# A change to a kernel

A Trainium2 kernel in raw Bass. Each change is traced through the code before it is run; then its result is given, and at the end why.

## The inputs

From the reference program:

~~~python
kernel_name = 'mk_early_fusion_d1_tok_img768_r4_b605f3'
~~~

The reference program's inputs, by name, type and shape:

~~~text
x: float32 [32, 3, 96, 96]
txt: float32 [32, 128, 192]
L0_tok_ln_gamma: float32 [3840]
L0_tok_ln_beta: float32 [3840]
L0_tok_W: float32 [192, 3840]
L0_tok_b: float32 [192]
L0_attn_w_key: float32 [512, 192]
L0_attn_w_value: float32 [512, 192]
L0_attn_w_query: float32 [512, 192]
L0_attn_w_gate: float32 [8, 192]
L0_attn_w_out: float32 [192, 512]
L0_ffn_norm_w: float32 [192]
L0_ffn_router_w: float32 [8, 192]
L0_ffn_gate_w: float32 [8, 384, 192]
L0_ffn_up_w: float32 [8, 384, 192]
L0_ffn_down_w: float32 [8, 192, 384]
~~~

## The kernel

This version passes the check below. Parts that the changes do not touch are left out, as marked.

~~~python
import itertools
from contextlib import ExitStack
import concourse.bass as bass
from concourse import mybir
ALU = mybir.AluOpType
ACT = mybir.ActivationFunctionType
AX = mybir.AxisListType
F32 = mybir.dt.float32
F32R = mybir.dt.float32r
BF16 = mybir.dt.bfloat16
I32 = mybir.dt.int32
U32 = mybir.dt.uint32
P = 128
B = 32
D = 192
DH = 96
GRID = 6
NPATCH = GRID * GRID
CH = 3
PARTS = 5
PFEAT = 16 * 16 * PARTS * CH
SEQ = 164
TQ = 4
# ... lines 24 to 30 stand in the diff
NH = 8
DK = 64
SPAD = CHUNKS * CHUNK
NE = 8
DE = 384
FC = DE // P
REGION = TILES * P + P
SLOTS = TILES * 2 + NE - 1
TAB = SLOTS + 2
D1 = P
D2 = D - P
LN_EPS = 1e-5
RMS_EPS = 1e-6
DECAY = 0.95
WRITE = 0.1
C_KEY, C_TOK = 0, CHUNKS
# ... lines 47 to 49 left out
C_SLOT = C_EXP + NE
C_DEST = C_SLOT + TAB
C_PAD = C_DEST + TILES
C_EPS = C_PAD + 2
C_SEL = C_EPS + 2
C_PICK = C_SEL + TQ
C_ONE = C_PICK + CHUNK
C_ALL = C_ONE + 2
WCOLS = 30
# ... lines 59 to 67 stand in the diff
UNITS = DOWN_UNITS + 3 * NE
# ... lines 69 to 75 stand in the diff
    def __init__(self, eng, sem):
        self.eng, self.sem, self.base, self.n = eng, sem, 0, 0
    def mark(self, ins):
        self.n += 1
        return ins.then_inc(self.sem, 1)
    def wait(self):
        self.eng.wait_ge(self.sem, self.base + self.n)
    def wait_apart(self):
        self.wait()
        self.eng.nop(nofuse=True)
    def link(self, ins):
        self.mark(ins)
        self.wait()
def build(nc, pixels, bands, text, W, bias, attn_w, par, norm_w, router_w, gu_w, down_w, consts, out):
    with ExitStack() as ctx:
# ... lines 91 to 100 left out
        def sb(name, shape, dt=F32):
            n = 4 if dt != BF16 else 2
            for s in shape[1:]:
                n *= s
            return at(name, shape, dt, room(n))
        def sem(name):
            return ctx.enter_context(nc.semaphore(name))
# ... lines 108 to 115 left out
        wkT = aw[0:DH, 0:1024].rearrange("p (m f) -> p m f", m=2)
        wvT = aw[0:DH, 1024:2048].rearrange("p (m f) -> p m f", m=2)
# ... lines 118 to 121 left out
        x0T = at("x0T", [DH, 2, SPAD], F32, r_gh + 15872)
        sqjunk = at("sqjunk", [P, CH, 16, 32], BF16, r_gh + 17280 + 1536)
        k0T, v0T = (at(n, [P, 4, SPAD], F32, r_gh + 17280 + 2816 * i) for i, n in enumerate(("k0T", "v0T")))
        r_wd = r_w + NE * 3 * 2 * DE * 4
        wa = at("wa", [P, NE * 3 * 2 * DE], F32R, r_w)
        wa5 = wa[:].rearrange("p (e r w f) -> p e r w f", e=NE, r=3, w=2)
        wd = at("wd", [P, NE * FC * 2 * D], F32R, r_wd)
        wd4 = wd[:].rearrange("p (g h d) -> p g h d", h=2, d=D)
        ring = [at(f"ring{i}", [P, DE], F32, r_gh + 18688 + 1536 * i) for i in range(RING)]
# ... lines 131 to 135 left out
        keysT = at("keysT", [DH, 2, CHUNKS, P], F32, r_kv)
        valsT = at("valsT", [DH, 2, CHUNKS, P], F32, r_kv + 2 * CHUNKS * P * 4)
# ... lines 138 to 159 left out
        wts = sb("wts", [P, TILES * 2])
        esum = sb("esum", [P, TILES])
# ... lines 162 to 164 left out
        cst = sb("cst", [P, C_ALL])
        ident = sb("ident", [P, P])
# ... lines 167 to 170 left out
        onesf = sb("onesf", [P, P])
        qpar = sb("qpar", [P, Q_ALL])
# ... lines 173 to 179 stand in the diff
        gpick = sb("gpick", [P, CHUNKS, CHUNK])
        gsum = sb("gsum", [P, CHUNKS])
        kgate = sb("kgate", [P, CHUNKS])
        sc = sb("sc", [P, 3, 12])
# ... lines 184 to 186 left out
        stats = sb("stats", [P, 9, 6])
        mvt = sb("mvt", [P, TILES, 2])
        lt = sb("lt", [P, 6, TILES])
        std1, rstd1, den1, a1, b1, aD = (lt[:, k, :] for k in range(6))
# ... lines 191 to 193 left out
        rs = sb("rs", [P, CHUNKS, 2, 4])
# ... lines 195 to 198 left out
        top8 = sb("top8", [P, CHUNKS * 4 * 8])
# ... lines 200 to 215 left out
        ydram = nc.dram_tensor("ydram", [2 * TOKENS + 4 * P, D], F32, kind="Internal").ap()
        bank = [ctx.enter_context(nc.psum_tensor(f"bank{i}", [P, 512], F32)) for i in range(5)]
        pair = ctx.enter_context(nc.psum_tensor("pair", [P, 1024], F32))
# ... lines 219 to 227 left out
        s_rawd, s_rawm = sem("raw_down_in"), [sem(f"raw_main_in{e}") for e in range(NE)]
        s_rawr = [sem(f"raw_rest_in{i}") for i in range(RING)]
# ... lines 230 to 235 left out
        s_sq = sem("squares")
        s_pat, s_patout, s_pv, s_psd = sem("patch_mm"), sem("patch_read"), sem("patch_var"), sem("patch_std")
        s_ptok = sem("patch_tokens")
        s_v0, s_sd0, s_x0n, s_x0t, s_x0T = (sem(n) for n in ("var0", "std0", "x0_norm", "x0T_mm", "x0T_out"))
        s_wqc, s_rw8, s_h1, s_zpad = sem("queries_centred"), sem("router_in"), sem("text_normed"), sem("pads_zeroed")
        s_rsel, s_pick, s_head = sem("selection_ready"), sem("selection_mm"), sem("selection_out")
        s_k0, s_k0out, s_k0head, s_v0head = (sem(n) for n in ("projection_mm", "projection_out", "key_head_out", "value_head_out"))
        s_kv, s_kvout, s_vvout, s_g8, s_g8out, s_gs, s_kgr = (sem(n) for n in (
            "kv_mm", "keys_out", "vals_out", "gate_mm", "gate_out", "gate_picked", "gate_ready"))
        s_v1, s_sd1, s_r1 = sem("var1"), sem("std1"), sem("rstd1")
        s_t, s_xT = sem("xT_mm"), sem("xT_out")
# ... lines 247 to 253 left out
        s_hi, s_lo, s_cnt = sem("expert_high"), sem("expert_low"), sem("counts_ready")
# ... lines 255 to 259 left out
        s_ht, s_hth, s_htl, s_dn, s_y = (sem(n) for n in (
            "hiddenT_mm", "hiddenT_high", "hiddenT_low", "down_mm", "y_ready"))
# ... lines 262 to 269 stand in the diff
        def seat(h):
            return NH // 2 * (h % 2) + h // 2
        def wcol(dr):
            return 6 * (dr + 1) + (0, 0, 3, 6)[dr + 1]
        def pipeline(eng, step, parts, ahead, peel=0):
# ... lines 275 to 281 left out
            with eng.Fori(0, n) as i:
                for b in range(2):
# ... lines 284 to 289 stand in the diff
            return 32 * (c // XBUF)
        def unit(n):
# ... lines 292 to 309 stand in the diff
                sp.dma_start(wraw[:, 15 * i:15 * i + 15, :], W[:, 15 * i:15 * i + 15, :]).then_inc(s_wraw[i], 16)
            for i in range(2):
                sp.dma_start(imgT[:, 2 * i:2 * i + 2], pixels[:, 2 * i:2 * i + 2]).then_inc(s_img[i], 16)
            for i in range(2):
                sp.dma_start(band[i][:], bands[:, i]).then_inc(s_band[i], 16)
            sp.dma_start(imgT[:, 4:6], pixels[:, 4:6]).then_inc(s_img[2], 16)
            sp.dma_start(hres3[:, PTILES:TILES, :], text).then_inc(s_txt, 16)
            sp.wait_ge(s_wprep, 1)
            sp.wait_ge(s_row, 1)
            for q in range(TQ):
                sp.dma_start(x0[32 * q:32 * q + 32, :], text[32 * q]).then_inc(s_x0, 16)
            sp.dma_start(imgT[:, 6:8], pixels[:, 6:8]).then_inc(s_img[3], 16)
            sp.dma_start(aw[:], attn_w).then_inc(s_attw, 16)
# ... lines 323 to 331 stand in the diff
            for r in range(2 * NE):
                if r >= RING:
                    sp.wait_ge(s_lo, DOWN_UNITS + 3 * ((r - RING) // 2) + (r - RING) % 2 + 2)
                for half in range(2):
                    sp.dma_start(ring[r % RING][64 * half:64 * half + 64, :], gu_w[P:D, r // 2, r % 2]).then_inc(s_rawr[r % RING], 16)
            sp.dma_start(disp[NE * REGION:NE * REGION + P, :], zrow[:]).then_inc(s_zf, 16)
# ... lines 338 to 347 left out
            def load_slot(s, b, first=False):
# ... lines 349 to 351 left out
                row = sp.value_load(tab[0:1, 0, bass.ds(s, 1)], min_val=0, max_val=NE * REGION)
# ... lines 353 to 356 left out
            with sp.Fori(0, SLOTS // 2 - 1) as i:
                for b in range(2):
                    load_slot(2 * i + 2 + b, b)
            if SLOTS % 2:
# ... lines 361 to 367 stand in the diff
                sp.wait_ge(s_out[side], 16 * 2 * -(-TILES // GROUP))
        @block.scalar
        def _(act):
            steps = Steps(act, s_act)
            act.dma_start(qpar[:], par).then_inc(s_par, 16)
            act.dma_start(cst[:], consts).then_inc(s_cst, 16)
# ... lines 374 to 388 left out
                square(sqjunk[:, :, 0:8, 0:16], band[i % 2][:, :, 8:16, 16 * j + 8:16 * j + 24], 12 * j + 3 * i + 2)
                square(sqjunk[:, :, 0:8, 0:16], band[(i + 1) % 2][:, :, 0:8, 16 * j + 8:16 * j + 24], 12 * j + 3 * i + 3)
# ... lines 391 to 408 stand in the diff
                act.wait_ge(s_pv, p + 1)
                nc.scalar.activation(sd2[:, p:p + 1], sd2[:, 16 + p:17 + p], ACT.Sqrt).then_inc(s_psd, 1)
# ... lines 411 to 414 left out
                if 0 < p < 5:
                    add_norm(p - 1)
                if p == 4:
# ... lines 418 to 439 stand in the diff
                    act.wait_ge(s_nu, c - 1)
# ... lines 441 to 451 stand in the diff
                if c >= 2:
                    act.wait_ge(s_nu, c - 1)
                nc.scalar.activation(crow[c % 2][:], bank[7][:, D:D + XC], ACT.Copy,
                                     scale=kgate[:, c:c + 1]).then_inc(s_rows, 1)
                nc.scalar.copy(arow[c % 2][:], bank[7][:, 0:D]).then_inc(s_rows, 1)
# ... lines 457 to 460 left out
            def std2(c):
# ... lines 462 to 464 left out
                nc.scalar.activation(sq[:, 1, 0:nt(c)], v, ACT.Sqrt, scale=1.0 + RMS_EPS,
                                     bias=cst[:, C_EPS + 1:C_EPS + 2]).then_inc(s_sd2, 1)
            def norm2(c):
# ... lines 468 to 475 left out
                for j in range(n):
                    nc.scalar.activation(xfd[c % XBUF][:, j, 0:D], hres3[:, 4 * c + j, :], ACT.Identity,
                                         scale=rs[:, c, 1, j:j + 1], bias=bb[:, c, 1, j:j + 1]).then_inc(s_xf, 1)
            def add_norm2(c):
                for j in range(nt(c)):
# ... lines 481 to 502 stand in the diff
            for c in range(CHUNKS):
                if c + 1 < CHUNKS:
                    xT_out(c + 1, 0)
# ... lines 506 to 519 left out
                std2(c)
                if c == 0:
# ... lines 522 to 527 stand in the diff
                    nc.scalar.copy(xh[b][:], bank[5][:, 0:2 * P]).then_inc(s_xh, 1)
                if "s" in parts:
# ... lines 530 to 534 left out
                if "t" in parts:
# ... lines 536 to 538 left out
                        act.wait_ge(s_y, k - 2)
                    nc.scalar.copy(ylo[o][:], bank[6 + o][:, D:2 * D]).then_inc(s_ylo, 1)
# ... lines 541 to 550 stand in the diff
            pool.memset(onesf[:], 1.0).then_inc(s_pool, 1)
            pool.memset(ident[:], 0.0).then_inc(s_pool, 1)
# ... lines 553 to 583 left out
        def _(pe):
# ... lines 585 to 615 left out
            def project(dst, w, hp, a, b):
                for m in range(2):
                    ins = pe.matmul(dst, w[:, m, P * hp:P * hp + P], x0T[:, m, a:b], start=(m == 0), stop=(m == 1))
                return ins
            def values_of(h, m, which):
# ... lines 621 to 627 stand in the diff
                    pe.wait_ge(s_kvout, 2 * hp + 6)
# ... lines 629 to 635 stand in the diff
                for m in range(2):
                    for o in range(2):
                        ins = pe.matmul(bank[4 + 2 * which + o][0:DH, 192 * m:192 * m + 192].rearrange(
                                            "p (c f) -> p c f", c=3)[:, :, CHUNK * hp:CHUNK * hp + CHUNK],
                                        values_of(2 * hp + o, m, which), (k0T, v0T)[which][64 * o:64 * o + 64, hp, 0:HEAD_S],
# ... lines 641 to 646 stand in the diff
            for m in range(2):
                ins = pe.transpose(bank[2][0:DH, P * m:P * m + P], x0n[:, DH * m:DH * m + DH], ident[:])
            ins.then_inc(s_x0t, 1)
            patch(7)
# ... lines 651 to 659 stand in the diff
            pe.wait_ge(s_k0out, 4)
# ... lines 661 to 701 stand in the diff
                for k in range(4):
                    pe.transpose(bank[7][:, DH * k:DH * k + DH], (keysT, valsT)[k // 2][:, k % 2, c, :], ident[0:DH, 0:DH])
# ... lines 704 to 722 left out
            def ranks(c):
# ... lines 724 to 726 left out
                pe.matmul(o, onesb[:], ecs[:, :, 0:nt(c)], start=False, stop=True).then_inc(s_pf, 1)
            def state(c):
                pe.wait_ge(s_ns, c + 1)
                for m in range(2):
# ... lines 731 to 737 stand in the diff
            rows(0)
# ... lines 739 to 832 left out
        def _(v):
# ... lines 834 to 863 left out
            v.tensor_scalar(rw8[:], rw8[:], rwm[:], None, ALU.subtract).then_inc(s_router, 1)
            st.mark(v.memset(eb[:], 0.0))
            st.link(v.memset(smask[:], 1.0))
            st.mark(v.memset(smask[:, :, 0:1], 0.0))
# ... lines 868 to 873 stand in the diff
            v.memset(x0T[:], 0.0).then_inc(s_zpad, 1)
            st.wait()
# ... lines 876 to 881 left out
            st.link(v.tensor_copy(zrow[:, D + 1:DROW], cst[:, C_PAD:C_PAD + 2]))
            mean, var, q = (sd2[:, 25 + k:26 + k] for k in range(3))
# ... lines 884 to 895 stand in the diff
                                       op0=ALU.mult, op1=ALU.add).then_inc(s_patout, 1)
            def patch_norm(p):
                i, j = p // 3, p % 3
                t, inv = tmp[p % 2], sd2[:, 28 + p % 2:29 + p % 2]
                v.wait_ge(s_patout, p + 1)
                v.wait_ge(s_psd, p + 1)
                st.link(v.reciprocal(inv, sd2[:, p:p + 1]))
                for q4 in range(4):
                    tt = GRID * (3 * (q4 // 2) + i) + 3 * (q4 % 2) + j
                    a, o = 32 * q4, 32 * (tt % TQ)
                    ins = v.scalar_tensor_tensor(out=hres3[o:o + 32, tt // TQ, :], in0=t[a:a + 32, :],
                                                 scalar=inv[a:a + 32, :], in1=constb[a:a + 32, :],
                                                 op0=ALU.mult, op1=ALU.add)
                ins.then_inc(s_ptok, 1)
            def bn1(tiles, at):
                for t in tiles:
                    st.mark(v.bn_stats(stats[:, t - at, :], hres3[:, t, :]))
                st.wait_apart()
                for t in tiles:
# ... lines 915 to 938 stand in the diff
                if 0 < p < 5:
                    scale1(p - 1)
                if p == 4:
# ... lines 942 to 948 left out
                    v.tensor_tensor(wq, wq, wqm[:].unsqueeze(2).to_broadcast([P, 4, D]), ALU.subtract).then_inc(s_wqc, 1)
                if p == 5:
                    v.wait_ge(s_sd0, 1)
                    st.link(v.reciprocal(sx[:, 2:3], sx[:, 0:1]))
                    v.wait_ge(s_v0, 1)
# ... lines 954 to 981 stand in the diff
                                    cst[:, C_PICK:C_PICK + CHUNK].unsqueeze(1).to_broadcast([P, CHUNKS, CHUNK]), ALU.mult))
# ... lines 983 to 990 stand in the diff
                v.wait_ge(s_kv, 3 * NH + NH + g - 1)
                v.tensor_copy(valsT[:, :, 0:3, 64 * g:64 * g + 64],
                              bank[6 + g][0:DH, 0:384].rearrange("p (m c s) -> p m c s", m=2, c=3)).then_inc(s_vvout, 1)
            v.wait_ge(s_kvout, NH + 2)
            v.memset(bank[4][0:DH, 0:2 * XC], 0.0).then_inc(s_st0, 1)
            st.wait()
# ... lines 997 to 1049 left out
            def places(c):
# ... lines 1051 to 1062 left out
                v.scalar_tensor_tensor(out=posu[x][:, 0:2 * n], in0=fi, scalar=float(REGION), in1=rk,
                                       op0=ALU.mult, op1=ALU.add).then_inc(s_pos, 1)
            def scale2(c):
                n = nt(c)
                v.wait_ge(s_sd2, c + 1)
                st.link(v.reciprocal(rs[:, c, :, 0:n], sq[:, :, 0:n]))
                st.mark(v.tensor_scalar(a2[:, c, 0:n], rs[:, c, 0, 0:n], 1.0, None, ALU.add))
# ... lines 1070 to 1091 stand in the diff
                    low(n)
                residual(c)
# ... lines 1094 to 1122 left out
            st.link(v.tensor_tensor(slotf[:, 1, :], slotf[:, 1, :], slotf[:, 2, :], ALU.add))
            st.link(v.tensor_scalar(slotf[:, 1, :], slotf[:, 1, :], float(P), float(NE * REGION), ALU.mult, ALU.min))
            st.link(v.tensor_scalar(slotf[:, 0, :], slotf[:, 0, :], float(NE - 1), None, ALU.min))
# ... lines 1126 to 1131 stand in the diff
                    v.scalar_tensor_tensor(out=dest[:, bass.ds(k + 2, 1)], in0=xs[b][:, 2 * P:2 * P + 1],
                                           scalar=slotf[:, 0, bass.ds(k + 2, 1)],
                                           in1=xs[b][:, 2 * P + 1 + b:2 * P + 2 + b],
                                           op0=ALU.not_equal, op1=ALU.add).then_inc(s_dest, 1)
                    v.wait_ge(s_xh, k + 3)
                    v.tensor_tensor(xl[b][:], bank[5][:, 0:2 * P], xh[b][:].bitcast(F32), ALU.subtract).then_inc(s_xlo, 1)
# ... lines 1138 to 1141 left out
                if "h" in parts:
                    v.wait_ge(s_hth, k + 1)
                    v.tensor_tensor(htl[b][:], bank[4][:, 0:DE], hth[b][:].bitcast(F32), ALU.subtract).then_inc(s_htl, 1)
                if "t" in parts:
                    o = 1 - b
                    v.wait_ge(s_ylo, k)
                    if not isinstance(k, int) or k > 2:
# ... lines 1149 to 1170 stand in the diff
                            ins = v.scalar_tensor_tensor(out=t, in0=y, scalar=wts[:, 2 * a + k:2 * a + k + 1], in1=t,
                                                         op0=ALU.mult, op1=ALU.add)
# ... lines 1173 to 1180 left out
def shape_constants():
# ... lines 1182 to 1191 left out
    for k in range(24):
        dr, s = k // 6 - 1, k // 3 % 2
        inner = (right if s == 0 else ~right) if dr in (0, 1) else np.zeros(P, bool)
# ... lines 1195 to 1201 stand in the diff
    c[:, C_PICK:C_PICK + CHUNK] = step[:, None] == np.arange(CHUNK)[None]
    c[0, C_ONE + 1] = 1.0
    c[:, C_EPS] = LN_EPS
# ... lines 1205 to 1269 left out
~~~

## The check

Each version is built for the chip and then run in the instruction-level simulator with its race detector on. The run must end, and the outputs must be finite and agree with the reference within bounds. A version can fail by a data race, a semaphore race, a deadlock, NaN or inf, wrong values, a read of memory that it has not written, or a refusal by the build. The simulator fills memory that was never written with NaN and refuses most reads of bytes that still belong to an earlier tile.

## Change 1, to the kernel above

~~~diff
--- before.py
+++ after.py
@@ -24,7 +24,6 @@
 TILES = SEQ // TQ
 PTILES = NPATCH // TQ
 CHUNK = 16
-TEXT0 = 2 * CHUNK
 HEAD_S = 3 * CHUNK
 CT_TILES = CHUNK // TQ
 CHUNKS = -(-SEQ // CHUNK)
@@ -59,9 +58,11 @@
 Q_GATE, Q_NORM, Q_GB = 0, 2 * P, 2 * P + 2
 Q_ALL = Q_GB + 2 * WCOLS
 EARLY = (0, 1, 2, 5, 6)
+LATE = (3, 4, 7, 8)
 DROW = D + 3
 TOKENS = B * SEQ
 GROUP = 4
+LOADS = (0, 1, 2, 4, 8, 12, 16, 20, 24, 28, 32, 36, 40, 41)
 XC = D + NE
 AC = XC + NE
 DOWN_UNITS = 4
@@ -69,7 +70,8 @@
 RING = 3
 PATCH_BANK = (0, 1, 5, 6)
 PROJ_BANK = (4, 7, 2, 3)
-LN_GROUPS = ((9, 17), (17, 25), (25, 33), (33, 41), (0, 9))
+LN_GROUPS = (range(9, 17), range(17, 25), range(25, 33), range(33, 41), EARLY, LATE)
+NORMED = tuple(t for g in LN_GROUPS for t in g)
 XBUF = 3
 TURNS = 2 * CHUNKS
 class Steps:
@@ -173,7 +175,7 @@
         wgR = qpar[0:DH, Q_GATE:Q_NORM].rearrange("p (m f) -> p m f", m=2)
         nwab = qpar[:, Q_NORM:Q_GB]
         gb = qpar[:, Q_GB:Q_ALL].rearrange("p (c k) -> p c k", k=2)
-        selr = sb("selr", [P, 2, PTILES, TQ])
+        selr = sb("selr", [P, 2, PTILES + 3, TQ])
         wqm = sb("wqm", [P, 4])
         rwm = sb("rwm", [NE, 1])
         rwsc = sb("rwsc", [DH, 2, NE])
@@ -262,8 +264,9 @@
         s_ylo = sem("down_low_out")
         s_exp, s_w, s_dest, s_dnow = (sem(n) for n in (
             "softmax_exp", "weights_ready", "result_rows", "result_rows_copied"))
-        s_yg = [sem(f"results_in{i}") for i in range(-(-TILES // GROUP))]
+        s_yg = [sem(f"results_in{i}") for i in range(len(LOADS) - 1)]
         s_fin, s_out = sem("final_ready"), [sem("out_stored_sp"), sem("out_stored_act")]
+        y_rows = ydram[0:2 * TOKENS, :].rearrange("(p n k) d -> p n (k d)", n=TILES, k=2)
         out_q = out.rearrange("b (n q) d -> q b n d", q=TQ)
         hres3 = hres.rearrange("p (n d) -> p n d", d=D)
         block = ctx.enter_context(nc.Block())
@@ -284,6 +287,13 @@
                     step(2 * i + (lo + b), b)
             for k in range(lo + 2 * n, last + 1):
                 step(k, k % 2, there(k))
+        def of_group(row, g):
+            if g < 4:
+                return row[:, LN_GROUPS[g][0]:LN_GROUPS[g][-1] + 1]
+            if g == 4:
+                return row[:, 0:7]
+            names = "p (a b) q -> p a b q" if len(row.shape) == 3 else "p (a b) -> p a b"
+            return row[:, 3:11].rearrange(names, b=4)[:, :, 0:2]
         def nt(c):
             return min(CT_TILES, TILES - CT_TILES * c)
         def scattered(c):
@@ -292,18 +302,19 @@
             k = n - DOWN_UNITS
             return None if k < 0 else (k // 3, k % 3)
         def turn_units(t):
-            return range(t * UNITS // TURNS, (t + 1) * UNITS // TURNS)
-        def load_results(eng, t):
-            n = min(GROUP, TILES - t)
+            n = UNITS - DOWN_UNITS
+            return range(DOWN_UNITS + max(0, t - 1) * n // (TURNS - 1), DOWN_UNITS + t * n // (TURNS - 1))
+        def load_results(eng, g):
+            t, n = LOADS[g], LOADS[g + 1] - LOADS[g]
             eng.dma_start(yall[:, 2 * D * t:2 * D * (t + n)].rearrange("p (n w) -> p n w", n=n),
-                          ydram[2 * P * t:2 * P * (t + n), :].rearrange("(n p k) d -> p n (k d)", p=P, k=2)
-                          ).then_inc(s_yg[t // GROUP], 16)
+                          y_rows[:, t:t + n, :]).then_inc(s_yg[g], 16)
         def store_results(eng, side):
             for t in range(0, TILES, GROUP):
                 n = min(GROUP, TILES - t)
                 eng.wait_ge(s_fin, t + n)
                 for q in (2 * side, 2 * side + 1):
                     eng.dma_start(out_q[q][:, t:t + n, :], hres3[32 * q:32 * q + 32, t:t + n, :]).then_inc(s_out[side], 16)
+        head_bank = (bank[0][:, 0:4 * HEAD_S], bank[2][:, P:P + 4 * HEAD_S])
         @block.sync
         def _(sp):
             for i in range(2):
@@ -323,9 +334,10 @@
             for i in range(2):
                 sp.wait_ge(s_sq, 12 + 9 * i)
                 sp.dma_start(band[i][:], bands[:, 2 + i]).then_inc(s_band[2 + i], 16)
+                if i == 0:
+                    sp.dma_start(wd4[:, :, 1, :].bitcast(F32), down_w).then_inc(s_rawd, 16)
             sp.wait_ge(s_sq, 30)
             sp.wait_ge(s_pat, PTILES)
-            sp.dma_start(wd4[:, :, 1, :].bitcast(F32), down_w).then_inc(s_rawd, 16)
             for e in range(NE):
                 sp.dma_start(wa5[:, e, 1].bitcast(F32), gu_w[0:P, e]).then_inc(s_rawm[e], 16)
             sp.wait_ge(s_kv, 4 * NH)
@@ -361,7 +373,7 @@
                 load_slot(SLOTS - 1, 0)
             for b in range(2):
                 sp.wait_ge(s_ys[b], 16 * ((SLOTS + 1 - b) // 2))
-            for g in range(0, TILES, 2 * GROUP):
+            for g in range(0, len(LOADS) - 1, 2):
                 load_results(sp, g)
             store_results(sp, 0)
             for side in range(2):
@@ -391,18 +403,34 @@
             def projection(n):
                 act.wait_ge(s_k0, n + 1)
                 to = (k0T, v0T)[n // 2]
-                nc.scalar.copy(to[:, 2 * (n % 2):2 * (n % 2) + 2, TEXT0:SPAD],
-                               bank[PROJ_BANK[n]][:, 0:2 * (SPAD - TEXT0)].rearrange("p (k s) -> p k s", k=2)).then_inc(s_k0out, 1)
+                nc.scalar.copy(to[:, 2 * (n % 2):2 * (n % 2) + 2, HEAD_S:SPAD],
+                               bank[PROJ_BANK[n]][:, 0:2 * (SPAD - HEAD_S)].rearrange("p (k s) -> p k s", k=2)).then_inc(s_k0out, 1)
             act.wait_ge(s_wprep, 1)
             act.wait_ge(s_row, 1)
             squares(0)
+            def high(n):
+                if unit(n) is None:
+                    if n == 0:
+                        act.wait_ge(s_rawd, 16)
+                    g = slice(6 * n, 6 * n + 6)
+                    ins = nc.scalar.copy(wd4[:, g, 0, :], wd4[:, g, 1, :].bitcast(F32))
+                else:
+                    e, k = unit(n)
+                    if k == 0:
+                        act.wait_ge(s_rawm[e], 16)
+                        ins = nc.scalar.activation(wa5[:, e, 0], wa5[:, e, 1].bitcast(F32), ACT.Copy, scale=nwab[:, 0:1])
+                    else:
+                        r = 2 * e + k - 1
+                        act.wait_ge(s_rawr[r % RING], 32 * (r // RING + 1))
+                        ins = nc.scalar.activation(wa5[:, e, 2, k - 1], ring[r % RING][:], ACT.Copy, scale=nwab[:, 1:2])
+                ins.then_inc(s_hi, 1)
             def std_text(g):
-                a, b = LN_GROUPS[g]
                 act.wait_ge(s_v1, g + 1)
-                nc.scalar.activation(std1[:, a:b], mvt[:, a:b, 1], ACT.Sqrt, bias=cst[:, C_EPS:C_EPS + 1]).then_inc(s_sd1, 1)
+                nc.scalar.activation(of_group(std1, g), of_group(mvt[:, :, 1], g), ACT.Sqrt,
+                                     bias=cst[:, C_EPS:C_EPS + 1]).then_inc(s_sd1, 1)
             def add_norm(g):
                 act.wait_ge(s_r1, g + 1)
-                for t in range(*LN_GROUPS[g]):
+                for t in LN_GROUPS[g]:
                     nc.scalar.activation(hres3[:, t, :], hres3[:, t, :], ACT.Identity, scale=a1[:, t:t + 1],
                                          bias=b1[:, t:t + 1]).then_inc(s_h1, 1)
             for p in range(9):
@@ -418,22 +446,30 @@
                     act.wait_ge(s_v0, 1)
                     nc.scalar.activation(sx[:, 0:1], mv0[:, 1:2], ACT.Sqrt, bias=cst[:, C_EPS:C_EPS + 1]).then_inc(s_sd0, 1)
                 if p == 7:
+                    std_text(4)
                     for n in range(4):
                         projection(n)
+                if 4 < p < 7:
+                    for n in range(2):
+                        high(2 * (p - 5) + n)
             def keys(h):
                 act.wait_ge(s_kv, h + 1)
-                nc.scalar.copy(keysT[:, :, 2:CHUNKS, CHUNK * seat(h):CHUNK * seat(h) + CHUNK],
-                               bank[4 + h % 4][0:DH, 0:2 * (SPAD - TEXT0)].rearrange("p (m c s) -> p m c s", m=2, s=CHUNK)
+                nc.scalar.copy(keysT[:, :, 3:CHUNKS, CHUNK * seat(h):CHUNK * seat(h) + CHUNK],
+                               bank[4 + h % 4][0:DH, 0:2 * (SPAD - HEAD_S)].rearrange("p (m c s) -> p m c s", m=2, s=CHUNK)
                                ).then_inc(s_kvout, 1)
-            std_text(4)
             for h in range(NH):
                 keys(h)
+            std_text(5)
+            nc.scalar.preload_act_table_set("sigmoid_and_others")
             act.wait_ge(s_pick, 1)
             add_norm(4)
             act.wait_ge(s_k0, 5)
-            nc.scalar.copy(k0T[:, :, 0:HEAD_S], bank[4][:, 0:4 * HEAD_S].rearrange("p (k s) -> p k s", k=4)).then_inc(s_k0head, 1)
+            nc.scalar.copy(k0T[:, :, 0:HEAD_S], head_bank[0].rearrange("p (k s) -> p k s", k=4)).then_inc(s_k0head, 1)
+            act.wait_ge(s_pick, 2)
+            add_norm(5)
             act.wait_ge(s_gs, 1)
             nc.scalar.activation(kgate[:], gsum[:], ACT.Sigmoid).then_inc(s_g8out, 1)
+            nc.scalar.preload_act_table_set("sqrt_and_others")
             def xT_out(c, half):
                 act.wait_ge(s_t, 2 * c + half + 1)
                 if c >= 2:
@@ -441,11 +477,11 @@
                 w = P * min(2, nt(c) - 2 * half)
                 nc.scalar.copy(xT[c % 2][:, :, 256 * half:256 * half + w],
                                bank[1][0:DH, :].rearrange("p (m s) -> p m s", m=2)[:, :, 0:w]).then_inc(s_xT, 1)
+            xT_out(0, 0)
             for g in range(2):
                 act.wait_ge(s_kv, 2 * NH + NH + g - 1)
                 nc.scalar.copy(keysT[:, :, 0:3, 64 * g:64 * g + 64],
                                bank[4 + g][0:DH, 0:384].rearrange("p (m c s) -> p m c s", m=2, c=3)).then_inc(s_kvout, 1)
-            xT_out(0, 0)
             xT_out(0, 1)
             def rows(c):
                 act.wait_ge(s_rt, c + 1)
@@ -481,22 +517,6 @@
                     t = hres3[:, 4 * c + j, :]
                     nc.scalar.activation(t, t, ACT.Identity, scale=a2[:, c, j:j + 1],
                                          bias=bb[:, c, 0, j:j + 1]).then_inc(s_upd, 1)
-            def high(n):
-                if unit(n) is None:
-                    if n == 0:
-                        act.wait_ge(s_rawd, 16)
-                    g = slice(6 * n, 6 * n + 6)
-                    ins = nc.scalar.copy(wd4[:, g, 0, :], wd4[:, g, 1, :].bitcast(F32))
-                else:
-                    e, k = unit(n)
-                    if k == 0:
-                        act.wait_ge(s_rawm[e], 16)
-                        ins = nc.scalar.activation(wa5[:, e, 0], wa5[:, e, 1].bitcast(F32), ACT.Copy, scale=nwab[:, 0:1])
-                    else:
-                        r = 2 * e + k - 1
-                        act.wait_ge(s_rawr[r % RING], 32 * (r // RING + 1))
-                        ins = nc.scalar.activation(wa5[:, e, 2, k - 1], ring[r % RING][:], ACT.Copy, scale=nwab[:, 1:2])
-                ins.then_inc(s_hi, 1)
             act.wait_ge(s_kgr, 1)
             rows(0)
             rows(1)
@@ -522,6 +542,9 @@
                     norm2(0)
             norm2(CHUNKS - 1)
             add_norm2(CHUNKS - 1)
+            act.wait_ge(s_w, 1)
+            nc.scalar.activation(top8[:, 0:8 * TILES], top8[:, 0:8 * TILES], ACT.Exp).then_inc(s_exp, 1)
+            nc.scalar.preload_act_table_set("silu_and_others")
             def step(k, b, parts="xsht"):
                 if "x" in parts:
                     act.wait_ge(s_xst, k + 3)
@@ -541,10 +564,8 @@
             pipeline(act, step, "xsht", (2, 1, 0, -1), peel=2)
             for b in range(2):
                 act.wait_ge(s_ys[b], 16 * ((SLOTS + 1 - b) // 2))
-            for g in range(GROUP, TILES, 2 * GROUP):
+            for g in range(1, len(LOADS) - 1, 2):
                 load_results(act, g)
-            act.wait_ge(s_w, 1)
-            nc.scalar.activation(top8[:, 0:8 * TILES], top8[:, 0:8 * TILES], ACT.Exp).then_inc(s_exp, 1)
             store_results(act, 1)
         @block.gpsimd
         def _(pool):
@@ -621,7 +642,7 @@
                 o = 64 * (h % 2)
                 return ((wq, k0T), (woT, v0T))[which][0][o:o + 64, h // 2, DH * m:DH * m + DH]
             def text_kv(which, hp):
-                w = SPAD - TEXT0
+                w = SPAD - HEAD_S
                 if hp >= 2:
                     pe.wait_ge((s_kvout, s_vvout)[which], 2 * hp - 2)
                 elif which:
@@ -629,7 +650,7 @@
                 for m in range(2):
                     for o in range(2):
                         ins = pe.matmul(bank[4 + 2 * (hp % 2) + o][0:DH, w * m:w * m + w], values_of(2 * hp + o, m, which),
-                                        (k0T, v0T)[which][64 * o:64 * o + 64, hp, TEXT0:SPAD], start=True, stop=True)
+                                        (k0T, v0T)[which][64 * o:64 * o + 64, hp, HEAD_S:SPAD], start=True, stop=True)
                         if m:
                             ins.then_inc(s_kv, 1)
             def head_kv(which, hp):
@@ -641,6 +662,16 @@
                                         start=True, stop=True)
                         if m:
                             ins.then_inc(s_kv, 1)
+            def turn(c, half):
+                tiles = range(4 * c + 2 * half, 4 * c + min(nt(c), 2 * half + 2))
+                pe.wait_ge(s_h1, 1 + max(NORMED.index(t) for t in tiles))
+                if c or half:
+                    pe.wait_ge(s_xT, 2 * c + half)
+                for jj, t in enumerate(tiles):
+                    for m in range(2):
+                        ins = pe.transpose(bank[1][0:DH, 256 * m + P * jj:256 * m + P * jj + P],
+                                           hres3[:, t, DH * m:DH * m + DH], ident[:])
+                ins.then_inc(s_t, 1)
             for p in range(1, 7):
                 patch(p)
             pe.wait_ge(s_x0n, 1)
@@ -651,9 +682,9 @@
             pe.wait_ge(s_attw, 16)
             pe.wait_ge(s_x0T, 1)
             for n in range(4):
-                w = SPAD - TEXT0
+                w = SPAD - HEAD_S
                 for k in range(2):
-                    ins = project(bank[PROJ_BANK[n]][:, w * k:w * k + w], (wkT, wvT)[n // 2], 2 * (n % 2) + k, TEXT0, SPAD)
+                    ins = project(bank[PROJ_BANK[n]][:, w * k:w * k + w], (wkT, wvT)[n // 2], 2 * (n % 2) + k, HEAD_S, SPAD)
                 ins.then_inc(s_k0, 1)
             patch(8)
             pe.wait_ge(s_patout, 8)
@@ -661,41 +692,41 @@
             pe.wait_ge(s_wqc, 1)
             for hp in range(4):
                 text_kv(0, hp)
+            x0sel = bank[2][0:DH, 0:2 * NPATCH].rearrange("p (m n q) -> p m n q", m=2, q=TQ)
+            def pick(tiles):
+                a, n = tiles[0], len(tiles)
+                pe.matmul(x0sel[:, :, a:a + n, :], onesf[:, 0:DH], selr[:, 1, a:a + n].unsqueeze(1).to_broadcast([P, 2, n, TQ]),
+                          start=True, stop=False)
+                for t in tiles:
+                    for m in range(2):
+                        ins = pe.matmul(x0sel[:, m, t, :], hres3[:, t, DH * m:DH * m + DH], selr[:, 0, t, :],
+                                        start=False, stop=(t == tiles[-1] and m == 1))
+                return ins
             pe.wait_ge(s_rsel, 1)
+            pick(EARLY[0:3])
+            pick(EARLY[3:5]).then_inc(s_pick, 1)
+            pe.wait_ge(s_rsel, 2)
+            pick(LATE[0:2])
+            pick(LATE[2:4]).then_inc(s_pick, 1)
+            text_kv(1, 0)
+            pe.wait_ge(s_head, 1)
+            pe.wait_ge(s_patout, 9)
+            for which in range(2):
+                for hp in range(4):
+                    ins = project(head_bank[which][:, HEAD_S * hp:HEAD_S * hp + HEAD_S], (wkT, wvT)[which], hp, 0, HEAD_S)
+                ins.then_inc(s_k0, 1)
+            text_kv(1, 1)
             for m in range(2):
-                o = (NPATCH * m, NPATCH * m + NPATCH)
-                pe.matmul(bank[2][0:DH, o[0]:o[1]], onesf[:, 0:DH], selr[:, 1].rearrange("p n q -> p (n q)"),
-                          start=True, stop=False)
-                for n in range(PTILES):
-                    ins = pe.matmul(bank[2][0:DH, o[0] + TQ * n:o[0] + TQ * n + TQ], hres3[:, n, DH * m:DH * m + DH],
-                                    selr[:, 0, n, :], start=False, stop=(n == PTILES - 1))
-            ins.then_inc(s_pick, 1)
-            for hp in range(4):
-                if hp == 2:
-                    pe.wait_ge(s_head, 1)
-                    for m in range(2):
-                        ins = pe.matmul(bank[3][:, 0:SPAD], wgR[:, m, :], x0T[:, m, :], start=(m == 0), stop=(m == 1))
-                    ins.then_inc(s_g8, 1)
-                text_kv(1, hp)
+                ins = pe.matmul(bank[3][:, 0:SPAD], wgR[:, m, :], x0T[:, m, :], start=(m == 0), stop=(m == 1))
+            ins.then_inc(s_g8, 1)
+            turn(0, 0)
+            text_kv(1, 2)
+            text_kv(1, 3)
             for which in range(2):
+                pe.wait_ge((s_k0head, s_v0head)[which], 1)
                 pe.wait_ge(s_vvout, 6 + 2 * which)
                 for hp in range(4):
-                    ins = project(bank[4 + 2 * which][:, HEAD_S * hp:HEAD_S * hp + HEAD_S], (wkT, wvT)[which], hp, 0, HEAD_S)
-                ins.then_inc(s_k0, 1)
-            for which in range(2):
-                pe.wait_ge((s_k0head, s_v0head)[which], 1)
-                for hp in range(4):
                     head_kv(which, hp)
-            def turn(c, half):
-                tiles = range(4 * c + 2 * half, 4 * c + min(nt(c), 2 * half + 2))
-                pe.wait_ge(s_h1, 32 + min(9, tiles[-1] + 1))
-                if c or half:
-                    pe.wait_ge(s_xT, 2 * c + half)
-                for jj, t in enumerate(tiles):
-                    for m in range(2):
-                        ins = pe.transpose(bank[1][0:DH, 256 * m + P * jj:256 * m + P * jj + P],
-                                           hres3[:, t, DH * m:DH * m + DH], ident[:])
-                ins.then_inc(s_t, 1)
             def rows(c):
                 if c:
                     pe.wait_ge(s_rows, 2 * c)
@@ -731,7 +762,6 @@
                     ins = pe.matmul(bank[4][0:DH, XC * m:XC * m + XC], arow[c % 2][:, DH * m:DH * m + DH], crow[c % 2][:],
                                     start=False, stop=True, skip_group_check=True)
                 ins.then_inc(s_nu, 1)
-            turn(0, 0)
             turn(0, 1)
             pe.wait_ge(s_kvout, NH + 2)
             pe.wait_ge(s_vvout, NH + 2)
@@ -868,6 +898,7 @@
             st.mark(v.memset(top8[:], 0.0))
             st.mark(v.memset(rs[:], 1.0))
             st.mark(v.memset(mv0[:], 1.0))
+            st.mark(v.memset(mvt[:, 3:5, :], 1.0))
             for i in range(2):
                 st.mark(v.memset(nst[i][:], 0.0))
             st.mark(v.memset(ecs[:], 0.0))
@@ -884,12 +915,12 @@
             def patch_out(p):
                 i, j = p // 3, p % 3
                 acc = bank[PATCH_BANK[p % 4]]
+                v.wait_ge(s_sq, 4 * min(p + 1, 3) + 3 * max(0, p - 2))
+                st.link(v.tensor_reduce(var, sc[:, j, 3 * i + 1:3 * i + 5], AX.X, ALU.add))
+                st.link(v.tensor_scalar(var, var, 1.0 / PFEAT, LN_EPS, ALU.mult, ALU.add))
                 v.wait_ge(s_pat, p + 1)
-                v.wait_ge(s_sq, 4 * min(p + 1, 3) + 3 * max(0, p - 2))
-                st.mark(v.tensor_scalar(mean, acc[:, D:D + 1], -1.0 / PFEAT, None, ALU.mult))
-                st.link(v.tensor_reduce(var, sc[:, j, 3 * i + 1:3 * i + 5], AX.X, ALU.add))
+                st.link(v.tensor_scalar(mean, acc[:, D:D + 1], -1.0 / PFEAT, None, ALU.mult))
                 st.link(v.tensor_tensor(q, mean, mean, ALU.mult))
-                st.link(v.tensor_scalar(var, var, 1.0 / PFEAT, LN_EPS, ALU.mult, ALU.add))
                 v.tensor_tensor(sd2[:, 16 + p:17 + p], var, q, ALU.subtract).then_inc(s_pv, 1)
                 t = tmp[p % 2]
                 v.scalar_tensor_tensor(out=t[:], in0=sumwb, scalar=mean, in1=acc[:, 0:D],
@@ -915,24 +946,56 @@
                     ins = v.bn_aggr(mvt[:, t, :], stats[:, t - at, :])
                 return ins
             def stats1(g):
-                a, b = LN_GROUPS[g]
                 if g == 0:
                     v.wait_ge(s_txt, 16)
-                bn1(range(a, b), a).then_inc(s_v1, 1)
+                bn1(LN_GROUPS[g], LN_GROUPS[g][0]).then_inc(s_v1, 1)
             def scale1(g):
-                a, b = LN_GROUPS[g]
                 v.wait_ge(s_sd1, g + 1)
+                std, inv, den, a, b, decayed, tok = (of_group(x, g) for x in (
+                    std1, rstd1, den1, a1, b1, aD, cst[:, C_TOK:C_TOK + TILES]))
                 st.wait()
-                st.mark(v.reciprocal(rstd1[:, a:b], std1[:, a:b]))
-                st.link(v.tensor_scalar(den1[:, a:b], std1[:, a:b], 1.0, None, ALU.add))
-                st.mark(v.tensor_scalar(a1[:, a:b], rstd1[:, a:b], 1.0, None, ALU.add))
-                v.scalar_tensor_tensor(out=b1[:, a:b], in0=mvt[:, a:b, 0], scalar=-1.0, in1=rstd1[:, a:b],
-                                       op0=ALU.mult, op1=ALU.mult).then_inc(s_r1, 1)
-                st.link(v.reciprocal(den1[:, a:b], den1[:, a:b]))
-                st.mark(v.tensor_tensor(aD[:, a:b], den1[:, a:b], cst[:, C_TOK + a:C_TOK + b], ALU.mult))
+                st.link(v.reciprocal(inv, std))
+                ins = v.scalar_tensor_tensor(out=b, in0=of_group(mvt[:, :, 0], g), scalar=-1.0, in1=inv, op0=ALU.mult, op1=ALU.mult)
+                if g < 4:
+                    st.mark(ins)
+                else:
+                    st.link(ins)
+                    shape = [P, 7, TQ] if g == 4 else [P, 2, 2, TQ]
+                    sel = cst[:, C_SEL:C_SEL + TQ].unsqueeze(1)
+                    if g == 5:
+                        sel = sel.unsqueeze(1)
+                    st.mark(v.tensor_tensor(of_group(selr[:, 0], g), sel.to_broadcast(shape),
+                                            inv.unsqueeze(g - 2).to_broadcast(shape), ALU.mult))
+                    v.tensor_tensor(of_group(selr[:, 1], g), sel.to_broadcast(shape),
+                                    b.unsqueeze(g - 2).to_broadcast(shape), ALU.mult).then_inc(s_rsel, 1)
+                v.tensor_scalar(a, inv, 1.0, None, ALU.add).then_inc(s_r1, 1)
+                st.link(v.tensor_scalar(den, std, 1.0, None, ALU.add))
+                st.link(v.reciprocal(den, den))
+                st.mark(v.tensor_tensor(decayed, den, tok, ALU.mult))
+            def low(n):
+                v.wait_ge(s_hi, n + 1)
+                if unit(n) is None:
+                    raw = wd4[:, 6 * n:6 * n + 6, 1, :]
+                    ins = v.tensor_tensor(raw, raw.bitcast(F32), wd4[:, 6 * n:6 * n + 6, 0, :].bitcast(F32), ALU.subtract)
+                else:
+                    e, k = unit(n)
+                    if k == 0:
+                        raw = wa5[:, e, 1]
+                        ins = v.scalar_tensor_tensor(out=raw, in0=raw.bitcast(F32), scalar=nwab[:, 0:1],
+                                                     in1=wa5[:, e, 0].bitcast(F32), op0=ALU.mult, op1=ALU.subtract)
+                    else:
+                        both = wa5[64:P, e, 2, k - 1, :]
+                        ins = v.scalar_tensor_tensor(out=both, in0=ring[(2 * e + k - 1) % RING][64:P, :], scalar=nwab[64:P, 1:2],
+                                                     in1=both.bitcast(F32), op0=ALU.mult, op1=ALU.subtract)
+                ins.then_inc(s_lo, 1)
             for p in range(9):
+                if p > 5:
+                    patch_norm(p - 1)
+                if p == 8:
+                    v.wait_ge(s_ptok, 8)
+                    st.mark(v.bn_stats(stats[:, 7, :], hres3[:, 7, :]))
                 patch_out(p)
-                if p:
+                if 0 < p < 6:
                     patch_norm(p - 1)
                 if p < 4:
                     stats1(p)
@@ -954,28 +1017,37 @@
                     v.tensor_scalar(x0n[:], x0[:], mv0[:, 0:1], sx[:, 2:3], ALU.subtract, ALU.mult).then_inc(s_x0n, 1)
                 if p == 6:
                     v.wait_ge(s_ptok, 6)
-                    st.mark(bn1(EARLY, 0))
+                    bn1(EARLY, 0).then_inc(s_v1, 1)
                     v.wait_ge(s_x0t, 1)
                     v.wait_ge(s_zpad, 1)
                     v.tensor_copy(x0T[:, :, NPATCH:SEQ].rearrange("p m (n q) -> p m q n", q=TQ),
                                   bank[2][0:DH, 0:2 * P].rearrange("p (m q n) -> p m q n", m=2, q=TQ)).then_inc(s_x0T, 1)
+                if p == 7:
+                    scale1(4)
+                if 4 < p < 7:
+                    for n in range(2):
+                        low(2 * (p - 5) + n)
             patch_norm(8)
             v.wait_ge(s_ptok, PTILES)
-            st.wait()
-            bn1([t for t in range(PTILES) if t not in EARLY], 0).then_inc(s_v1, 1)
-            scale1(4)
-            v.wait_ge(s_r1, 5)
-            sel = cst[:, C_SEL:C_SEL + TQ].unsqueeze(1).to_broadcast([P, PTILES, TQ])
-            st.mark(v.tensor_tensor(selr[:, 0], sel, rstd1[:, 0:PTILES].unsqueeze(2).to_broadcast([P, PTILES, TQ]), ALU.mult))
-            v.tensor_tensor(selr[:, 1], sel, b1[:, 0:PTILES].unsqueeze(2).to_broadcast([P, PTILES, TQ]), ALU.mult).then_inc(s_rsel, 1)
+            for t in (3, 4, 8):
+                st.mark(v.bn_stats(stats[:, t, :], hres3[:, t, :]))
+            st.wait_apart()
+            for t in LATE:
+                ins = v.bn_aggr(mvt[:, t, :], stats[:, t, :])
+            ins.then_inc(s_v1, 1)
+            scale1(5)
             def vals(h):
                 v.wait_ge(s_kv, NH + h + 1)
-                v.tensor_copy(valsT[:, :, 2:CHUNKS, CHUNK * seat(h):CHUNK * seat(h) + CHUNK],
-                              bank[4 + h % 4][0:DH, 0:2 * (SPAD - TEXT0)].rearrange("p (m c s) -> p m c s", m=2, s=CHUNK)
+                v.tensor_copy(valsT[:, :, 3:CHUNKS, CHUNK * seat(h):CHUNK * seat(h) + CHUNK],
+                              bank[4 + h % 4][0:DH, 0:2 * (SPAD - HEAD_S)].rearrange("p (m c s) -> p m c s", m=2, s=CHUNK)
                               ).then_inc(s_vvout, 1)
-            v.wait_ge(s_pick, 1)
+            v.wait_ge(s_pick, 2)
             v.tensor_copy(x0T[:, :, 0:NPATCH], bank[2][0:DH, 0:2 * NPATCH].rearrange("p (m s) -> p m s", m=2)).then_inc(s_head, 1)
-            for h in range(4):
+            for h in range(2):
+                vals(h)
+            v.wait_ge(s_k0, 6)
+            v.tensor_copy(v0T[:, :, 0:HEAD_S], head_bank[1].rearrange("p (k s) -> p k s", k=4)).then_inc(s_v0head, 1)
+            for h in range(2, 4):
                 vals(h)
             v.wait_ge(s_g8, 1)
             st.link(v.tensor_tensor(gpick[:], bank[3][:, 0:SPAD].rearrange("p (c s) -> p c s", s=CHUNK),
@@ -983,8 +1055,6 @@
             v.tensor_reduce(gsum[:], gpick[:], AX.X, ALU.add).then_inc(s_gs, 1)
             for h in range(4, NH):
                 vals(h)
-            v.wait_ge(s_k0, 6)
-            v.tensor_copy(v0T[:, :, 0:HEAD_S], bank[6][:, 0:4 * HEAD_S].rearrange("p (k s) -> p k s", k=4)).then_inc(s_v0head, 1)
             v.wait_ge(s_g8out, 1)
             v.tensor_tensor(kgate[:], kgate[:], cst[:, C_KEY:C_KEY + CHUNKS], ALU.mult).then_inc(s_kgr, 1)
             for g in range(2):
@@ -1070,22 +1140,6 @@
                 v.scalar_tensor_tensor(out=bb[:, c, :, 0:n], in0=mv2[:, 0:n, 0].unsqueeze(1).to_broadcast([P, 2, n]),
                                        scalar=-1.0, in1=rs[:, c, :, 0:n], op0=ALU.mult, op1=ALU.mult).then_inc(s_s2, 1)
                 v.wait_ge(s_s2, c + 1)
-            def low(n):
-                v.wait_ge(s_hi, n + 1)
-                if unit(n) is None:
-                    raw = wd4[:, 6 * n:6 * n + 6, 1, :]
-                    ins = v.tensor_tensor(raw, raw.bitcast(F32), wd4[:, 6 * n:6 * n + 6, 0, :].bitcast(F32), ALU.subtract)
-                else:
-                    e, k = unit(n)
-                    if k == 0:
-                        raw = wa5[:, e, 1]
-                        ins = v.scalar_tensor_tensor(out=raw, in0=raw.bitcast(F32), scalar=nwab[:, 0:1],
-                                                     in1=wa5[:, e, 0].bitcast(F32), op0=ALU.mult, op1=ALU.subtract)
-                    else:
-                        both = wa5[64:P, e, 2, k - 1, :]
-                        ins = v.scalar_tensor_tensor(out=both, in0=ring[(2 * e + k - 1) % RING][64:P, :], scalar=nwab[64:P, 1:2],
-                                                     in1=both.bitcast(F32), op0=ALU.mult, op1=ALU.subtract)
-                ins.then_inc(s_lo, 1)
             mask(0)
             for c in range(CHUNKS):
                 for n in turn_units(2 * c):
@@ -1126,6 +1180,16 @@
             st.mark(v.tensor_copy(tab[:, 0, :], slotf[:, 1, :]))
             v.tensor_copy(tab[:, 1, :], slotf[:, 0, :]).then_inc(s_tab, 1)
             st.wait()
+            t4 = top8[:].rearrange("p (c j e) -> p c j e", j=4, e=8)
+            t3 = top8[:, 0:8 * TILES].rearrange("p (n e) -> p n e", e=8)
+            st.link(v.tensor_tensor(t4, t4, rs[:, :, 1, :].unsqueeze(3).to_broadcast([P, CHUNKS, 4, 8]), ALU.mult))
+            st.link(v.tensor_copy(esum[:], t3[:, :, 0]))
+            v.tensor_tensor(t3, t3, esum[:].unsqueeze(2).to_broadcast([P, TILES, 8]), ALU.subtract).then_inc(s_w, 1)
+            v.wait_ge(s_exp, 1)
+            st.link(v.tensor_reduce(esum[:], t3, AX.X, ALU.add))
+            st.link(v.reciprocal(esum[:], esum[:]))
+            st.link(v.tensor_tensor(wts[:].rearrange("p (n k) -> p n k", k=2), t3[:, :, 0:2],
+                                    esum[:].unsqueeze(2).to_broadcast([P, TILES, 2]), ALU.mult))
             def step(k, b, parts="xght"):
                 if "x" in parts:
                     v.wait_ge(s_xst, k + 3)
@@ -1149,22 +1213,13 @@
                         v.wait_ge(s_ys[o], 8 * (k - 1 - o))
                     v.tensor_tensor(ysb[o][:], bank[6 + o][:, 0:D], ylo[o][:], ALU.add).then_inc(s_y, 1)
             pipeline(v, step, "xght", (2, 1, 0, -1), peel=2)
-            t4 = top8[:].rearrange("p (c j e) -> p c j e", j=4, e=8)
-            t3 = top8[:, 0:8 * TILES].rearrange("p (n e) -> p n e", e=8)
-            st.link(v.tensor_tensor(t4, t4, rs[:, :, 1, :].unsqueeze(3).to_broadcast([P, CHUNKS, 4, 8]), ALU.mult))
-            st.link(v.tensor_copy(esum[:], t3[:, :, 0]))
-            v.tensor_tensor(t3, t3, esum[:].unsqueeze(2).to_broadcast([P, TILES, 8]), ALU.subtract).then_inc(s_w, 1)
-            v.wait_ge(s_exp, 1)
-            st.link(v.tensor_reduce(esum[:], t3, AX.X, ALU.add))
-            st.link(v.reciprocal(esum[:], esum[:]))
-            st.link(v.tensor_tensor(wts[:].rearrange("p (n k) -> p n k", k=2), t3[:, :, 0:2],
-                                    esum[:].unsqueeze(2).to_broadcast([P, TILES, 2]), ALU.mult))
             v.wait_ge(s_upd, TILES)
             for n in range(TILES):
-                if n % GROUP == 0:
-                    v.wait_ge(s_yg[n // GROUP], 16)
                 if n % 2 == 0:
                     pair = range(n, min(n + 2, TILES))
+                    for a in pair:
+                        if a in LOADS:
+                            v.wait_ge(s_yg[LOADS.index(a)], 16)
                     for k in range(2):
                         for a in pair:
                             t, y = hres[:, D * a:D * (a + 1)], yall[:, 2 * D * a + D * k:2 * D * a + D * k + D]
@@ -1195,7 +1250,7 @@
         c[:, C_STAT + k] = 1.0 + inner
     c[:, C_EXP:C_EXP + NE] = np.arange(NE)
     c[:, C_SLOT:C_SLOT + TAB] = np.arange(TAB)
-    c[:, C_DEST:C_DEST + TILES] = 2 * (P * np.arange(TILES)[None] + p[:, None])
+    c[:, C_DEST:C_DEST + TILES] = 2 * (np.arange(TILES)[None] + TILES * p[:, None])
     c[:, C_PAD] = 2 * (TOKENS + p)
     c[:, C_PAD + 1] = 2 * (TOKENS + P + p)
     c[:, C_SEL:C_SEL + TQ] = p[:, None] == B * np.arange(TQ)[None]
~~~

### Trace

1. The hunks in order.
 - TEXT0 goes; text columns now start at HEAD_S=48. LATE, LOADS and NORMED are added; LN_GROUPS becomes six sequences.
 - selr grows from 9 to 12 tiles (96 bytes per partition). s_yg has 13 semaphores. of_group, y_rows and head_bank are new. turn_units changes.
 - SP: down_w is loaded after the first band reload. Result loads alternate over LOADS.
 - ACT: high moves up and runs at p=5,6; std_text(4) runs at p=7 and std_text(5) after keys; table preloads appear; Exp moves before the expert pipeline.
 - PE: pick in two groups, head projections into bank 0 and bank 2, turn(0,0) earlier.
 - DVE: patch_out reordered, scale1 rewritten, low runs early, vals and v0head reordered, softmax moved earlier.
 - Constants: C_DEST becomes partition-major.

2. Column counts. SPAD=11*16=176, so the text width is 128. The projection writes 2*128=256 columns and text_kv 256; keysT[:, :, 3:11] holds 8 chunks of 16, again 128. The head supplies chunks 0 to 2 through 48 columns. Chunk 2 used to be written by both and is now written only by the head. SEQ=164 while x0T covers up to 176, and the memset of x0T covers the padding. The projection at p=7 reads columns 48 to 175, all text or zero, so it needs no head columns. Shapes agree.

3. of_group. g=4 covers columns 0:7, which include 3 and 4, not yet computed. g=5 takes 3:11 viewed as (4,2) and keeps the first two of each pair-of-four: "(a b)" with b=4 gives a=2 and [:, :, 0:2] selects 3,4,7,8. For selr, 3:11 along the tile axis needs 11 of its 12 tiles. For g=4, mvt[:,3:5] is memset to 1.0, so the square root, reciprocal and b are finite at 3 and 4. Is that memset before bn_aggr writes? It is marked in the prologue and st.wait follows x0T's memset. ACT reads mvt after s_v1≥5, and the increment of bn1(EARLY) is later on DVE. This closes.

4. s_v1 order: stats1(0..3) give 1 to 4, EARLY at p=6 gives 5, LATE gives 6. ACT std_text(4) at p=7 waits 5, std_text(5) waits 6. Could ACT at p=7 block DVE? DVE at p=7 runs patch_norm(6), patch_out(7), then scale1(4), which waits s_sd1≥5. ACT reaches std_text(4) after Sqrt for patch 7, which waits s_pv≥8, supplied by patch_out(7). No cycle.

5. patch_norm(p-1) precedes patch_out(p) for p>5. At p=6, patch_norm(5) runs first; p=5 ended with patch_norm(4) because 0<5<6. Each patch_norm runs once, with patch_norm(8) after the loop. patch_norm(5) waits s_psd≥6, which ACT gives at p=5 before high(0). At p=8, bn_stats(7) waits s_ptok≥8, given by patch_norm(7) just before. Tile 7: patch 7 (i=2,j=1) gives tt = 6*(3*(q4//2)+2)+3*(q4%2)+1 = 13,16,31,34, tiles 3,4,7,8. So what completes tile 7? Tile 7 holds tt 28..31: tt 28 is row 4, column 4 (patch i=1,j=1=4), 29 is patch 5, 30 is patch 6, 31 is patch 7. All are at most 7, hence s_ptok≥8 suffices. EARLY after s_ptok≥6: tiles 0,1,2 hold rows 0 and 1, tiles 5 and 6 hold tt 20..27, rows 3 and 4, columns 2..5 and 0..3; i is at most 1. Correct.

6. stats slots. bn1(EARLY,...) now passes at=LN_GROUPS... only in stats1; EARLY uses at=0, indices up to 6. The p=8 write to slot 7 and the tail writes to 3,4,8 use separate slots. Text groups used 0..7 with waits between. The p=8 mark is covered by the tail's wait_apart.

7. Early high and low. SP issues down_w after s_sq≥12, while wd sits at r_wd. Which earlier buffers lie under wd? The deciding base addresses (r_w, r_gh and what overlaps them) are partly left out. The old order waited s_sq≥30 and s_pat≥9 before both down_w and the main weights. wa lies at r_w, for 8*3*2*384*4=73728 bytes, and wd follows, 8*3*2*192*4=36864 bytes. Image and W buffers are plausible residents, but the printed lines do not place imgT, wraw or band. The ACT high(0) wait s_rawd≥16 holds: the reload is on the queue before SP waits s_sq≥21. At p=5,6 ACT issues high(0..3) at four units; DVE low(0..3) match s_hi≥1..4. turn_units then starts at DOWN_UNITS=4: n=UNITS-4=24, over TURNS-1=21; t=0 gives range(4,4), t=1 gives 4..4 (24//21=1), t=21 gives up to 28. All units run once, in order. ring reloads wait s_lo 4+3*((r-3)//2)+(r-3)%2+2, matching n order.

8. Does the early high deadlock? ACT p=5 waits s_rawd; SP must pass s_sq≥12 and everything queued earlier: attn_w, pixels, s_wprep, s_row. All precede the loop's waits in the old order too, and down_w follows only band reload 0. This closes.

9. scale1 hazards. `inv` is linked, then b. For g<4 b is marked, then a increments s_r1 without waiting on the mark. ACT add_norm reads a1 and b1 after s_r1≥g+1. Is b ordered? DVE queue is FIFO, and the s_r1 increment belongs to a later DVE instruction than b's. The old code relied on the mirror of this: a1 was marked and b1 carried s_r1, with no wait between. Completion in order on a strict FIFO engine covers it. For g≥4 b is linked. selr[0] is marked and selr[1] carries s_rsel, the same form. Group 4 writes selr tiles 0..6, group 5 overwrites 3,4,7,8; PE pick(EARLY) reads 0,1,2 and 5,6 only. Disjoint from 3,4 and 7,8, so no race. b for g=5 has shape [P,2,2], unsqueeze(3) gives [P,2,2,1]; sel is unsqueezed twice to [P,1,1,4]. Legal.

10. PSUM accumulation in pick. Each group has start=True on tiles a..a+n-1 for both m, then accumulating matmuls without start. pick(EARLY[0:3]) finishes before pick(EARLY[3:5]) starts, and so on; each start clears the bank's bits in the quadrants, but finished groups only keep data. The Trainium skill says bits, not data, are cleared. x0sel column range is 2*36=72 in bank 2. Who used bank 2 last before `pick`? projection n=2 (PROJ_BANK 4,7,2,3), read before s_k0out≥4, which PE waits. Fine.

11. head_bank: bank 0 columns 0:192 and bank 2 columns 128:320. Bank 0 is a patch bank (patch 8 uses PATCH_BANK[0]=0); PE waits s_patout≥9. Bank 2 head projections: DVE reads bank 2 for s_head, awaited first. The project groups run start/stop one after another. ACT reads bank 0 after s_k0≥5, DVE reads bank 2 after s_k0≥6, i.e. after the increments on their last matmuls. DVE writes v0T[0:48] while PE text_kv reads v0T[48:]: disjoint bytes. Next PE writers of banks 0 and 2 are rows and state work behind left-out lines; head_kv waits s_k0head and s_v0head before them.

12. PE order around turn(0,0): it waits s_h1≥1+max(NORMED.index) for tiles 0,1. NORMED has 32 text tiles, then EARLY at 32..36, so s_h1≥34. ACT add_norm(4) waits s_pick≥1, then writes hres3 tiles 0,1,2,5,6. PE pick reads those for s_pick≥1 before. For LATE, s_pick≥2 precedes add_norm(5). Tile 3 index 37, tile 2 index 34: turn(0,1) waits 39. bank 1 was a patch bank; patout≥9 passed. ACT xT_out(0,0) comes after kgate, which waits s_gs, which follows s_g8 before turn on PE, and DVE vals(0..3), needing text_kv(1,0) and (1,1), both earlier. text_kv(1,2) waits s_vvout≥2, fine. No cycle.

13. text_kv(1,0) waits s_kvout≥6, text_kv(1,1) waits 8: supplied by keys. head_kv(0) writes banks 4,5 after s_vvout≥6, head_kv(1) banks 6,7 after 8. In order.

14. Softmax moved earlier. DVE waits s_exp≥1; ACT Exp waits s_w after add_norm2 of the last chunk, and needs no DVE step work. DVE rs is ready from scale2 earlier. SP needs s_tab, already incremented. top8 and esum have no other printed user later. Closes.

15. Results. C_DEST=2*(n+41p); ydram rows are viewed "(p n k) d", row 2*(41p+n)+k. 2*TOKENS=10496=128*41*2. The maximum row 10495 and pads follow unchanged. slots b add xs's column. LOADS spans differ: 1,1,2,4...,1; t=40 to 41 last. The final loop waits s_yg when a is in LOADS: pair (0,1) waits both; 2,4,8..40 all even. Every load is awaited; side g parity covers 0..12. Exactness: float 10495 is fine.

16. Forecast: no fault stands. The riskiest new access is the early down_w load over wd: what lies under wd, if anything, is only partly printed, and the load stands behind SP's wait s_sq≥12. Against PE's reads, the selr overwrite of tiles 3,4 is closed by the `pick` sets being disjoint. A pass is the likely result, with a race over the early load as the main residue.

Verdict before the run: it passes the check (chance of passing: 73 in 100).

### Result

The version passed the check. It also gave the right result on a Trainium2 chip.

## Why change 1 passed

A near version failed with a data race:

~~~text
RaceCondition: Single-core race (core 0)
WRITE(v0T_59) without proper synchronization with prior op READ(v0T_59) which is PE instruction #329, but this WRITE is only synchronized with PE instructions through #326.
Prior Instruction I-1987 :  PE Matmult out=[dt.float32@pair_set+656:[[1024, 96], [1, 144]]] in=[dt.float32@v0T_59_set+208:[[704, 64], [1, 144]], dt.float32@aw_53_set+3104:[[3584, 64], [1, 96]]] start_tensor_calc=True stop_tensor_calc=True tile_size=(64, 128) tile_position=(0, 0)  update:S[kv_mm]++1
[cut]
~~~

From that version to this one (the hunks that bear on the fault; 5 others are left out):

~~~diff
--- before.py
+++ after.py
@@ -644,5 +643,5 @@
                 return ((wq, k0T), (woT, v0T))[which][0][o:o + 64, h // 2, DH * m:DH * m + DH]
             def text_kv(which, hp):
-                w = SPAD - TEXT0
+                w = SPAD - HEAD_S
                 if hp >= 2:
                     pe.wait_ge((s_kvout, s_vvout)[which], 2 * hp - 2)
@@ -652,5 +651,5 @@
                     for o in range(2):
                         ins = pe.matmul(bank[4 + 2 * (hp % 2) + o][0:DH, w * m:w * m + w], values_of(2 * hp + o, m, which),
-                                        (k0T, v0T)[which][64 * o:64 * o + 64, hp, TEXT0:SPAD], start=True, stop=True)
+                                        (k0T, v0T)[which][64 * o:64 * o + 64, hp, HEAD_S:SPAD], start=True, stop=True)
                         if m:
                             ins.then_inc(s_kv, 1)
~~~

The riskiest point is the value-head copy, moved ahead of most text-value work. DVE writes `v0T[:, :, 0:HEAD_S]`, columns 0 to 47, after `v.wait_ge(s_k0, 6)` and vals(0), vals(1). PE issues `text_kv(1, 1)` only after the head projections that raise `s_k0` to 6, so that wait cannot cover its reads. Safety comes from disjoint columns: `(k0T, v0T)[which][64 * o:64 * o + 64, hp, HEAD_S:SPAD]` reads 48 to 175.

The near version read from TEXT0=32. The message's READ is `v0T_59+208` with 144 columns: 208 = 176+32, so hp=1, columns 32 to 175, sharing 32 to 47 with the write. It says the write is ordered only through PE #326, while the read is #329. The writing instruction is not named; it is likely the DVE head copy, and #326 likely the last head projection. The deciding rule comes from the message: a write must be synchronized with an earlier read of the same bytes.

In the kernel before the change the same reads from TEXT0 were safe. The head projections followed every `text_kv`, and the DVE copy followed every `vals`, so all reads had finished.

The trace in hindsight. Step 11 decided it: "DVE writes v0T[0:48] while PE text_kv reads v0T[48:]: disjoint bytes", the very overlap of the near version. Step 12 is false at "turn(0,1) waits 39": tiles 2 and 3 have NORMED indices 34 and 37, so it waits 38. Step 3 is false at "viewed as (4,2)": b=4 gives (2,4).

Step 16 ranked the down_w load above this hazard. Step 7 left what lies under that load to unprinted addresses; the pass settles that doubt for the simulator, and the chip result was right too. Step 9 leaned on in-order completion, where the skill page states only a strict FIFO queue for VectorE. Step 11 is also wrong to name `state` as a next writer of banks 0 and 2: the printed `state` writes `bank[4]`, and the printed transposes of `rows` write `bank[7]`. Any later writers of banks 0 and 2 stand in left-out lines.

To carry over. When a copy into part of a buffer moves ahead of matmuls that still read that buffer, check that its columns are disjoint from theirs or that its wait covers the last of them.
